# A change to a kernel

A Trainium2 kernel in raw Bass. Each change is traced through the code before it is run; then its result is given, and at the end why.

## The inputs

The reference program's inputs, by name, type and shape:

~~~text
x: float32 [128, 64, 384]
adj: float32 [128, 64, 64]
L0_gnn_W_left: float32 [2, 384, 384]
L0_gnn_W_right: float32 [2, 384, 384]
L0_gnn_W_lin: float32 [2, 384, 384]
L0_gnn_b_lin: float32 [2, 384]
L0_gnn_ln_a: float32 [2, 384]
L0_gnn_ln_b: float32 [2, 384]
L1_gnn_Wl: float32 [2, 384, 384]
L1_gnn_bl: float32 [2, 384]
L1_gnn_Ws: float32 [2, 384, 384]
L1_gnn_bs: float32 [2, 384]
L1_gnn_Wr: float32 [2, 384, 384]
L1_gnn_br: float32 [2, 384]
L1_gnn_ln_w: float32 [2, 384]
L1_gnn_ln_b: float32 [2, 384]
~~~

## The kernel

This version passes the check below. Parts that the changes do not touch are left out, as marked.

~~~python
import numpy as np
import concourse.bass as bass
from concourse import mybir
from contextlib import ExitStack
F32 = mybir.dt.float32
F32R = mybir.dt.float32r
ALU = mybir.AluOpType
ACT = mybir.ActivationFunctionType
AX = mybir.AxisListType
GRAPHS, NODES, D = 128, 64, 384
LAYERS = 2
P = 128
KC = D // P
GT = 4
GROUPS = GRAPHS * NODES // (GT * P)
PAIR = 2
STEPS = GROUPS // PAIR
INST = LAYERS * PAIR
# ... lines 19 to 21 left out
TEMPER = 1.0 / float(np.sqrt(D))
CROSS = -float(2.0 ** 100)
# ... lines 24 to 26 left out
        self.jobs, self.body, self.last = len(body), body, last
        self.ahead = body.index(head[0]) if head else len(body)
# ... lines 29 to 31 left out
        skips = [body.index(name) for name in skips]
# ... lines 33 to 42 left out
        order = self.last if isinstance(step, int) and step == STEPS - 1 else self.body
        return (step + 1) * self.jobs + (order.index(name) + 1)
    def drained(self, name, step):
        return self.done(name, step) + CREDIT
# ... lines 47 to 51 left out
def as_f32(ap):
    return ap.bitcast(F32)
# ... lines 54 to 60 left out
class Core:
    def __init__(self, nc, ctx, next_weights):
        def sb(name, shape, dt=F32):
            return ctx.enter_context(nc.sbuf_tensor("core_" + name, shape, dt))
        def sem(name):
            return ctx.enter_context(nc.semaphore("core_" + name))
        self.ident = sb("ident", [P, P])
        self.W = [[[sb(f"w{l}{m}{s}", [P, KC, D], F32R) for s in range(2)] for m in range(3)] for l in range(LAYERS)]
        self.X = [sb(f"x{g}", [P, GT, D]) for g in range(PAIR)]
# ... lines 70 to 76 stand in the diff
        self.next_x_in, self.next_a_in = sem("next_x_in"), sem("next_a_in")
        self.stored = [sem(f"stored{g}") for g in range(PAIR)]
        self.all_stored = (STEPS + 1) * 16
def network0(nc, core, x, x_t, adj, adj_t, w_left, w_right, w_lin_t, b_lin, ln_a, ln_b, out):
    def plan():
# ... lines 82 to 98 stand in the diff
        def sb(name, shape, dt=F32):
            return ctx.enter_context(nc.sbuf_tensor("n0_" + name, shape, dt))
        def sem(name):
            return ctx.enter_context(nc.semaphore("n0_" + name))
        ident, W, X, O, A, bank, ubank = core.ident, core.W, core.X, core.O, core.A, core.bank, core.ubank
        bias, gain, beta = (sb(n, [P, LAYERS, D]) for n in ("bias", "gain", "beta"))
# ... lines 105 to 107 left out
        HT = [[sb(f"ht{g}{s}", [P, KC, GT * P], F32R) for s in range(2)] for g in range(PAIR)]
        N = [sb(f"n{s}", [P, KC, 2, GT * P], F32R) for s in range(2)]
        HB = sb("hb", [P, SLOTS, D])
        HL = [sb(f"hl{s}", [P, GT, HLW], F32R) for s in range(2)]
        UM = [sb(f"um{k}", [P, 2, 2, P]) for k in range(2)]
        E = sb("e", [P, GT, P])
        PR = [sb(f"p{s}", [P, GT, P], F32R) for s in range(2)]
        half, mhalf = sb("half", [P, GT]), sb("mhalf", [P, GT])
        ST, MV = sb("st", [P, GT, 6]), sb("mv", [P, GT, 2])
        WS, SD, FC = sb("ws", [P, GT]), sb("sd", [P, GT]), sb("fc", [P, GT])
        ST2, MV2, VE = sb("st2", [P, GT, 6]), sb("mv2", [P, GT, 2]), sb("ve", [P, GT])
        RS, NB = ([sb(f"{n}{g}", [P, GT]) for g in range(PAIR)] for n in ("rs", "nb"))
        scratch, scratch2 = sb("scratch", [P, 8]), sb("scratch2", [P, 4, GT])
        raw = [sb(f"raw{i}", [P, KC, D]) for i in range(4)]
        stage = [r[:, :, :] for r in raw] + [o[:, 0:KC, :] for o in O]
        bank_full = sem("bank_full")
        drained = sem("drained")
# ... lines 125 to 127 left out
        ht_hi, n_hi = sem("ht_hi"), sem("n_hi")
        u_full, u_masked, u_added = sem("u_full"), sem("u_masked"), sem("u_added")
        e_done, p_done, p_hi, p_lo = sem("e_done"), sem("p_done"), sem("p_hi"), sem("p_lo")
# ... lines 131 to 133 left out
        v_done = sem("v_done")
        w_in = [[sem(f"w_in{m}{k}") for k in range(KC)] for m in range(len(stage))]
        c_in, w_hi, w_lo, zeroed, made = (sem(n) for n in ("c_in", "w_hi", "w_lo", "zeroed", "made"))
# ... lines 137 to 139 left out
        ag = adj.rearrange("(g t q) j i -> g q j t i", q=2, t=GT)
        atg = adj_t.rearrange("(g t q) i j -> g q i t j", q=2, t=GT)
# ... lines 142 to 147 stand in the diff
            def weight(m, k):
                sp.dma_start(stage[m][:, k], mats[m][0][k * P:(k + 1) * P]).then_inc(w_in[m][k], 16)
            def next_weight(i):
                sp.dma_start(raw[i % len(raw)][:, :, :], core.next_mats[i][0].rearrange("(k p) h -> p k h", p=P)).then_inc(core.next_w_in[i], 16)
# ... lines 152 to 221 left out
        def _(pe):
            pe.wait_ge(made, MADE)
            pe.wait_ge(bank_full, jobs.ahead)
            def start(name, it):
                pe.wait_ge(drained, jobs.free(name, it))
                return bank[jobs.bank_of[name]]
            def head(it, l, g):
                pe.wait_ge(o_ready, it * PAIR + g + 1)
                for c in range(KC):
                    ps = start(("T", l, g, c), it)
                    for t in range(GT):
                        last = pe.transpose(ps[:, t * P:(t + 1) * P], O[g][:, t, c * P:(c + 1) * P], ident[:, :])
                    last.then_inc(bank_full, 1)
# ... lines 235 to 241 stand in the diff
                    if i == 0:
                        if l == 0:
                            pe.wait_ge(xt_lo, (it * PAIR + g) * KC + k + 1)
                        else:
                            pe.wait_ge(drained, jobs.drained(("T", l, g, k), it))
                    if c == 0:
                        weight_ready(l, g, side, k)
# ... lines 249 to 255 stand in the diff
                for k in range(2):
                    pe.wait_ge(u_masked, n * 2 + (k + 1))
                    for t in range(2):
                        cols = slice((2 * k + t) * P, (2 * k + t + 1) * P)
                        for c in range(KC):
                            for j, (a, b) in enumerate(TERMS):
# ... lines 262 to 268 stand in the diff
                for c in range(KC):
# ... lines 270 to 305 stand in the diff
                _, l, kind = mats[m]
                act.wait_ge(w_in[m][k], 16)
                act.activation(W[l][kind][0][:, k, :], stage[m][:, k], ACT.Copy).then_inc(w_hi, 1)
            def next_weight(i):
# ... lines 310 to 314 left out
            def split_x(it, g, c):
                if not (isinstance(it, int) and it == 0):
                    act.wait_ge(bank_full, jobs.done(("H", LAYERS - 1, g, GT - 1), it - 1))
                act.wait_ge(xt_in[c], (it * PAIR + g + 1) * 16)
                act.activation(HT[g][0][:, c, :], F[:, c, :], ACT.Copy).then_inc(ht_hi, 1)
            def split_t(it, l, g):
                for c in range(KC):
                    name = ("T", l, g, c)
                    act.wait_ge(bank_full, jobs.done(name, it))
                    act.activation(HT[g][0][:, c, :], bank[jobs.bank_of[name]][:, :], ACT.Relu).then_inc(ht_hi, 1)
            def split_n(it, l, g):
                for i in range(2 * KC):
                    name = ("N", l, g, i)
                    act.wait_ge(bank_full, jobs.done(name, it))
                    act.activation(N[0][:, i % KC, i // KC, :], bank[jobs.bank_of[name]][:, :], ACT.Copy).then_inc(n_hi, 1)
            def exps(it, l, g):
                n = it * INST + (l * PAIR + g)
                for k in range(2):
                    act.wait_ge(u_added, n * 2 + (k + 1 + 2))
                    act.activation(E[:, 2 * k:2 * k + 2, :], E[:, 2 * k:2 * k + 2, :], ACT.Exp, scale=TEMPER).then_inc(e_done, 1)
            def split_p(it, l, g):
                n = it * INST + (l * PAIR + g)
                for k in range(2):
                    act.wait_ge(p_done, n * 2 + (k + 1 + 2))
                    act.activation(PR[0][:, 2 * k:2 * k + 2, :], E[:, 2 * k:2 * k + 2, :], ACT.Copy).then_inc(p_hi, 1)
            def split_h(it, l, g, t):
                act.wait_ge(drained, jobs.drained(("H", l, g, t), it))
                act.activation(HL[0][:, t, 0:D], HB[:, t % SLOTS, :], ACT.Copy).then_inc(hl_hi, 1)
            def normalise(it, g):
                act.wait_ge(nb_ready, it * PAIR + (g + 1))
                for t in range(GT):
                    ins = act.activation(O[g][:, t, :], O[g][:, t, :], ACT.Identity, bias=NB[g][:, t:t + 1], scale=RS[g][:, t:t + 1])
                ins.then_inc(o_out, 1)
            def body(it, first=False, last=False):
                for k in range(INST):
                    l, g = divmod(k, PAIR)
# ... lines 351 to 367 stand in the diff
                            for c in range(KC):
                                split_weight(m, c)
                    if k == 0 and not first:
                        normalise(it - 1, 1)
# ... lines 372 to 378 stand in the diff
            for m in range(1, HEAD_MATS):
                for c in range(KC):
                    split_weight(m, c)
            body(0, first=True)
# ... lines 383 to 389 stand in the diff
        def _(pool):
            identity(pool, ident, zeroed, made)
# ... lines 392 to 430 left out
            def split_h(it, l, g, t):
                pool.wait_ge(hl_hi, (it * INST + (l * PAIR + g)) * GT + (t + 1))
                pool.tensor_tensor(HL[1][:, t, 0:D], HB[:, t % SLOTS, :], as_f32(HL[0][:, t, 0:D]), ALU.subtract).then_inc(hl_lo, 1)
            def deviation(it, l, g):
                pool.wait_ge(var_ready, it * INST + (l * PAIR + g + 1))
                pool.tensor_tensor(SD[:, :], MV[:, :, 1], half[:, :], ALU.pow).then_inc(sd_ready, 1)
# ... lines 437 to 439 left out
            def body(it, first=False, last=False):
# ... lines 441 to 463 stand in the diff
                        masks(it, 1)
                    split_h(it, l, g, 3)
                    if k == INST - 1:
# ... lines 467 to 481 stand in the diff
                _, l, kind = mats[m]
                dve.wait_ge(w_hi, m * KC + k + 1)
                dve.tensor_tensor(W[l][kind][1][:, k, :], stage[m][:, k], as_f32(W[l][kind][0][:, k, :]), ALU.subtract).then_inc(w_lo, 1)
            def next_weight(i):
                _, l, m = core.next_mats[i]
                dve.wait_ge(core.next_w_hi, i + 1)
                dve.tensor_tensor(W[l][m][1][:, :, :], raw[i % len(raw)][:, :, :],
                                  as_f32(W[l][m][0][:, :, :]), ALU.subtract).then_inc(core.next_w_lo, 1)
            def split_x(it, g, c):
                dve.wait_ge(ht_hi, (it * INST + g) * KC + (c + 1))
                dve.tensor_tensor(HT[g][1][:, c, :], F[:, c, :], as_f32(HT[g][0][:, c, :]), ALU.subtract).then_inc(xt_lo, 1)
            dve.memset(scratch[:, 0:1], 0.0).then_inc(drained, CREDIT + jobs.ahead)
# ... lines 494 to 500 stand in the diff
                count[0] += 1
                ins.then_inc(v_done, 1)
                return count[0]
            def own(it, k):
                dve.wait_ge(v_done, it * V_STEPS + k)
            def full(name, it):
                dve.wait_ge(bank_full, jobs.done(name, it))
                return bank[jobs.bank_of[name]]
            def split_t(it, l, g):
                for c in range(KC):
                    ps = full(("T", l, g, c), it)
# ... lines 512 to 522 stand in the diff
                if l == 0:
                    dve.wait_ge(a_free[g], it + 1)
                for k in range(2):
                    dve.wait_ge(u_full, n * 2 + (k + 1))
# ... lines 527 to 537 stand in the diff
                    pair = (t0, t0 + 1)
# ... lines 539 to 546 stand in the diff
                        ins = dve.bn_aggr(MV[:, t, :], ST[:, t, :])
                        if t == GT - 1:
                            ins.then_inc(var_ready, 1)
                        else:
                            a[t] = step(ins)
                    for t in pair:
# ... lines 553 to 566 stand in the diff
                    if l == LAYERS - 1:
                        s[t] = step(ins)
# ... lines 569 to 580 left out
            def final_statistics(now, it, g, s):
# ... lines 582 to 592 left out
                dve.tensor_scalar(VE[:, :], MV2[:, :, 1], 1e-5, None, ALU.add).then_inc(var2_ready, 1)
            def minus_mean(it, g):
# ... lines 595 to 645 stand in the diff
                split_weight(0, c)
# ... lines 647 to 650 left out
            body(0, first=True)
            with dve.Fori(1, STEPS - 1, 1) as it:
# ... lines 653 to 665 stand in the diff
        order = []
        for k in range(INST):
            l, g = divmod(k, PAIR)
            nl, ng = following(k)
# ... lines 670 to 676 left out
    HEAD = [("T", 0, 0, c) for c in range(KC)]
    jobs = Plan(plan(False), plan(True), HEAD, skips=[("C", l, 0, 0) for l in range(LAYERS)])
    BT = 2
    SLOTS = 4
    ctx = ExitStack()
    with ctx:
        def sb(name, shape, dt=F32):
# ... lines 684 to 692 stand in the diff
        HT = [sb(f"ht{g}", [P, 2, KC, GT * P], F32R) for g in range(PAIR)]
# ... lines 694 to 701 stand in the diff
        ES, DG = sb("es", [P, GT, P]), sb("dg", [P, GT])
# ... lines 703 to 705 left out
        ST, MV = sb("st", [P, GT, 6]), sb("mv", [P, GT, 2])
        SS, DEN, D2, VV, FC = (sb(n, [P, GT]) for n in ("ss", "den", "d2", "vv", "fc"))
        ST2, MV2, VE = sb("st2", [P, GT, 6]), sb("mv2", [P, GT, 2]), sb("ve", [P, GT])
        RS, NB = ([sb(f"{n}{g}", [P, GT]) for g in range(PAIR)] for n in ("rs", "nb"))
        scratch, scratch2 = sb("scratch", [P, 12]), sb("scratch2", [P, 4, GT])
        bank_full = sem("bank_full")
# ... lines 712 to 730 stand in the diff
        block = ctx.enter_context(nc.Block())
# ... lines 732 to 761 left out
        def _(pe):
            pe.wait_ge(bank_full, jobs.ahead)
            def start(name, it):
                pe.wait_ge(drained, jobs.free(name, it))
                return bank[jobs.bank_of[name]]
            def head(it, l, g):
# ... lines 768 to 772 left out
                for c in range(KC):
# ... lines 774 to 777 left out
                    last.then_inc(bank_full, 1 + jobs.behind if before_loop else 1)
# ... lines 779 to 810 stand in the diff
                    for c in range(KC):
# ... lines 812 to 826 left out
            def body(it, last=False):
                for k in range(INST):
                    l, g = divmod(k, PAIR)
# ... lines 830 to 836 stand in the diff
                    project(it, l, g, 3, (UPPER,))
# ... lines 838 to 843 left out
                    if on:
                        scores(*ahead)
# ... lines 846 to 852 stand in the diff
            with pe.Fori(0, STEPS - 1, 1) as it:
# ... lines 854 to 856 left out
        def _(act):
            act.activation(identr[:, :], ident[:, :], ACT.Copy).then_inc(identr_made, 1)
            def split_t(it, l, g):
                for c in range(KC):
                    name, step = ("T", l, g, c), it - (l == 0 and g == 0)
                    act.wait_ge(bank_full, jobs.done(name, step))
# ... lines 863 to 885 stand in the diff
                    act.activation(HL[0][:, m, t, 0:D], HB[:, (2 * t + m) % SLOTS, :], ACT.Copy).then_inc(hl_hi, 1)
            def split_p(it, l, g):
                pl, pg = divmod((l * PAIR + g - 1) % INST, PAIR)
                act.wait_ge(em_done, it * INST + (l * PAIR + g + 2))
                act.wait_ge(bank_full, jobs.done(("C", pl, pg, GT - 1), it - (l == 0 and g == 0)))
                act.activation(PR[0][:, :, :, :], EM[:, :, :, :], ACT.Copy).then_inc(p_hi, 1)
# ... lines 892 to 896 left out
            def body(it, first=False, last=False):
                for k in range(INST):
# ... lines 899 to 906 left out
                    if on:
                        split_t(*ahead)
# ... lines 909 to 915 stand in the diff
                    if k == INST - 1:
# ... lines 917 to 923 stand in the diff
                body(it)
            body(STEPS - 1, last=True)
# ... lines 926 to 932 stand in the diff
            pool.wait_ge(made, 1)
            pool.memset(as_f32(HL[1][:, :, :, D:HLW]), 0.0)
# ... lines 935 to 952 left out
            def diagonal(it, l, g):
                n = it * INST + (l * PAIR + g)
# ... lines 955 to 961 stand in the diff
                pool.tensor_tensor(PR[1][:, :, :, :].rearrange("p s t i -> p (s t i)"), EM[:, :, :, :].rearrange("p s t i -> p (s t i)"),
                                   as_f32(PR[0][:, :, :, :]).rearrange("p s t i -> p (s t i)"), ALU.subtract).then_inc(p_lo, 1)
            def deviation(it, l, g):
                pool.wait_ge(var_ready, it * INST + (l * PAIR + g + 1))
                pool.tensor_tensor(FC[:, :], VV[:, :], mhalf[:, :], ALU.pow).then_inc(sd_ready, 1)
# ... lines 967 to 992 left out
        V_RESIDUAL = 4 * GT - 1
        V_STEPS = INST * (3 * GT + 2) + PAIR * V_RESIDUAL
        @block.vector
        def _(dve):
            dve.memset(scratch[:, 0:1], 0.0).then_inc(drained, CREDIT + jobs.ahead)
            for g in range(PAIR):
                dve.memset(scratch[:, 2 + g:3 + g], 0.0).then_inc(stored[g], 16)
            dve.memset(scratch[:, 4:5], 0.0).then_inc(dg_done, 1)
# ... lines 1001 to 1010 stand in the diff
                ins.then_inc(v_done, 1)
                return count[0]
            def own(it, k):
                dve.wait_ge(v_done, it * V_STEPS + k)
            def full(name, it):
                dve.wait_ge(bank_full, jobs.done(name, it))
                return bank[jobs.bank_of[name]]
            def split_t(it, l, g):
                for c in range(KC):
# ... lines 1020 to 1025 left out
                    else:
                        dve.scalar_tensor_tensor(lo, ps[:, :], 0.0, hi, ALU.max, ALU.subtract).then_inc(drained, 1)
# ... lines 1028 to 1043 stand in the diff
                    ps = full(("R", l, g, (t, m)), it)
                    if m == SELF:
# ... lines 1046 to 1050 left out
            def mask_exp(it, l, g):
                n = it * INST + (l * PAIR + g)
# ... lines 1053 to 1061 stand in the diff
                dve.tensor_reduce(DG[:, :], ES[:, :, :], AX.X, ALU.add).then_inc(dg_done, 1)
            def statistics(it, l, g):
# ... lines 1064 to 1121 left out
            def minus_mean(it, g):
                dve.wait_ge(rs_ready, it * PAIR + (g + 1))
                dve.scalar_tensor_tensor(NB[g][:, :], MV2[:, :, 0], -1.0, RS[g][:, :], ALU.mult, ALU.mult).then_inc(nb_ready, 1)
            def body(it, first=False, last=False):
                count[0] = V_RESIDUAL if first else 0
                for k in range(INST):
# ... lines 1128 to 1147 left out
                    if ended:
                        minus_mean(before, 1 - g)
# ... lines 1150 to 1156 stand in the diff
                dve.wait_ge(core.stored[g], core.all_stored)
            body(0, first=True)
# ... lines 1159 to 1170 left out
        core = Core(nc, ctx, (a["L1_gnn_Wl"], a["L1_gnn_Wr"], a["L1_gnn_Ws"]))
# ... lines 1172 to 1195 left out
~~~

## The check

Each version is built for the chip and then run in the instruction-level simulator with its race detector on. The run must end, and the outputs must be finite and agree with the reference within bounds. A version can fail by a data race, a semaphore race, a deadlock, NaN or inf, wrong values, a read of memory that it has not written, or a refusal by the build. The simulator fills memory that was never written with NaN and refuses most reads of bytes that still belong to an earlier tile. The race detector takes semaphore waits and drains, with what follows from them, as order. Queue order serves between TensorE's matmuls and transposes, except in the row-tile case below; on another engine it does not order a compute instruction's write after an earlier compute instruction's read, whatever the distance. It also counts as data races, when nothing orders them, two engines on one PSUM bank and 32-partition quadrant, reads included; two matmuls from different row tiles of one tiling mode into one bank and quadrant; and two Pool instructions in which different Q7 cores both read or both write the same 16 partitions, the cores being counted from each operand's start partition. A wait on an engine's compute instruction covers its earlier compute instructions. Most reads of SBUF or PSUM bytes last written under another tensor's name are refused, padding included.

## Change 1, to the kernel above

~~~diff
--- before.py
+++ after.py
@@ -70,7 +70,8 @@
         self.O = [sb(f"o{g}", [P, GT, D]) for g in range(PAIR)]
         self.A = [sb(f"a{g}", [P, GT, P]) for g in range(PAIR)]
         self.bank = [ctx.enter_context(nc.psum_tensor(f"core_bank{i}", [P, 512], F32)) for i in range(RING)]
-        self.ubank = [ctx.enter_context(nc.psum_tensor(f"core_u{i}", [P, 512], F32)) for i in range(PAIR)]
+        self.upair = ctx.enter_context(nc.psum_tensor("core_u", [P, PAIR, 512], F32))
+        self.ubank = [self.upair[:, i] for i in range(PAIR)]
         self.next_mats = [(next_weights[m][l], l, m) for l in range(LAYERS) for m in range(3)]
         self.next_w_in = [sem(f"next_w_in{m}") for m in range(len(self.next_mats))]
         self.next_w_hi, self.next_w_lo = sem("next_w_hi"), sem("next_w_lo")
@@ -82,17 +83,18 @@
         order = []
         for k in range(INST):
             l, g = divmod(k, PAIR)
-            pl, pg = divmod(k - 1, PAIR)
+            pl, pg = divmod((k - 1) % INST, PAIR)
             nl, ng = following(k)
             order += [("N", l, g, i) for i in range(KC)]
-            order += [("C", pl, pg, t) for t in range(GT)] if k else []
+            order += [("C", pl, pg, t) for t in range(GT)]
             order += [("N", l, g, i) for i in range(KC, 2 * KC)]
             order += [("H", l, g, t) for t in range(GT - 1)]
             order += [("T", nl, ng, c) for c in range(KC)] if nl else []
             order += [("H", l, g, GT - 1)]
-        order += [("C", LAYERS - 1, PAIR - 1, t) for t in range(GT)]
         return order
-    jobs = Plan(plan(), plan(), [], skips=[("H", *divmod(k, PAIR), 0) for k in range(INST)])
+    jobs = Plan(plan(), plan(), [], skips=[("N", *divmod(k, PAIR), 0) for k in range(INST)])
+    def combined(it, l, g):
+        return it + (l * PAIR + g == INST - 1)
     SLOTS = 4
     ctx = ExitStack()
     with ctx:
@@ -142,6 +144,7 @@
         LEFT, RIGHT, LIN = range(3)
         mats = [(w[l], l, kind) for l in range(LAYERS) for kind, w in ((LEFT, w_left), (RIGHT, w_right), (LIN, w_lin_t))]
         HEAD_MATS = len(mats) // LAYERS
+        NEXT_MATS = (range(0, 2), range(2, 3), range(3, len(core.next_mats)))
         block = ctx.enter_context(nc.Block())
         @block.sync
         def _(sp):
@@ -235,7 +238,7 @@
             def weight_ready(l, g, kind, k=KC - 1):
                 if g == 0:
                     pe.wait_ge(w_lo, (l * HEAD_MATS + kind) * KC + k + 1)
-            def project_scores(it, l, g, i):
+            def project_scores(it, l, g, i, absent=0):
                 side, c = i // KC, i % KC
                 ps = start(("N", l, g, i), it)
                 for k in range(KC):
@@ -249,7 +252,7 @@
                     for j, (a, b) in enumerate(TERMS):
                         last = pe.matmul(ps[:, :], lhsT=W[l][side][a][:, k, c * P:(c + 1) * P],
                                          rhs=HT[g][b][:, k, :], start=(k == 0 and j == 0), stop=(k == KC - 1 and j == 2))
-                last.then_inc(bank_full, 1)
+                last.then_inc(bank_full, 1 + absent)
             def scores(it, l, g):
                 n = it * INST + (l * PAIR + g)
                 pe.wait_ge(drained, jobs.drained(("N", l, g, 2 * KC - 1), it))
@@ -262,7 +265,7 @@
                                 last = pe.matmul(ubank[k][:, t * 2 * P:(t + 1) * 2 * P], lhsT=HT[g][a][:, c, cols],
                                                  rhs=N[b][:, c, :, cols], start=(c == 0 and j == 0), stop=(c == KC - 1 and j == 2))
                     last.then_inc(u_full, 1)
-            def project(it, l, g, t):
+            def project(it, l, g, t, absent=0):
                 ps = start(("H", l, g, t), it)
                 if t == 0:
                     weight_ready(l, g, LIN)
@@ -270,36 +273,39 @@
                     for j, (a, b) in enumerate(TERMS):
                         last = pe.matmul(ps[:, 0:D], lhsT=HT[g][a][:, c, t * P:(t + 1) * P],
                                          rhs=W[l][2][b][:, c, :], start=(c == 0 and j == 0), stop=(c == KC - 1 and j == 2))
-                last.then_inc(bank_full, 1)
+                last.then_inc(bank_full, 1 + absent)
             def combine(it, l, g):
                 n = it * INST + (l * PAIR + g)
                 for t in range(GT):
-                    ps = start(("C", l, g, t), it)
+                    ps = start(("C", l, g, t), combined(it, l, g))
                     pe.wait_ge(p_lo, n * 2 + (t // 2 + 1 + 2))
                     pe.wait_ge(hl_lo, n * GT + (t + 1 + SLOTS))
                     for j, (a, b) in enumerate(TERMS):
                         last = pe.matmul(ps[:, 0:HLW], lhsT=PR[a][:, t, :], rhs=HL[b][:, t, :], start=(j == 0), stop=(j == 2))
                     last.then_inc(bank_full, 1)
-            def body(it):
+            def body(it, first=False, last=False):
                 for k in range(INST):
                     l, g = divmod(k, PAIR)
                     nl, ng = following(k)
+                    none_before = first and k == 0
                     for i in range(KC):
-                        project_scores(it, l, g, i)
-                    if k:
-                        combine(it, *divmod(k - 1, PAIR))
+                        project_scores(it, l, g, i, GT if none_before and i == KC - 1 else 0)
+                    if not none_before:
+                        combine(it if k else it - 1, *divmod((k - 1) % INST, PAIR))
                     for i in range(KC, 2 * KC):
                         project_scores(it, l, g, i)
                     project(it, l, g, 0)
+                    project(it, l, g, 1)
                     scores(it, l, g)
-                    project(it, l, g, 1)
                     project(it, l, g, 2)
                     if nl:
                         head(it, nl, ng)
-                    project(it, l, g, 3)
-                combine(it, LAYERS - 1, PAIR - 1)
-            with pe.Fori(0, STEPS, 1) as it:
+                    project(it, l, g, 3, KC if last and k == INST - 1 else 0)
+            body(0, first=True)
+            with pe.Fori(1, STEPS - 1, 1) as it:
                 body(it)
+            body(STEPS - 1, last=True)
+            combine(STEPS - 1, LAYERS - 1, PAIR - 1)
         @block.scalar
         def _(act):
             def split_weight(m, k):
@@ -351,17 +357,15 @@
                     nl, ng = following(k)
                     split_n(it, l, g)
                     split_h(it, l, g, 0)
+                    split_h(it, l, g, 1)
+                    if not nl and not (k and last):
+                        for c in range(KC):
+                            split_x(it + (k == INST - 1), ng, c)
                     exps(it, l, g)
-                    split_h(it, l, g, 1)
                     split_h(it, l, g, 2)
                     if nl:
                         split_t(it, nl, ng)
-                        split_p(it, l, g)
-                    else:
-                        split_p(it, l, g)
-                        if not (k and last):
-                            for c in range(KC):
-                                split_x(it + (k == INST - 1), ng, c)
+                    split_p(it, l, g)
                     split_h(it, l, g, 3)
                     if k == 0 and first:
                         for m in range(HEAD_MATS, len(mats)):
@@ -372,7 +376,8 @@
                     if k == INST - 1:
                         normalise(it, 0)
                     if last and k >= PAIR:
-                        next_weight(k - PAIR)
+                        for i in NEXT_MATS[k - PAIR]:
+                            next_weight(i)
             for c in range(KC):
                 split_x(0, 0, c)
                 split_weight(0, c)
@@ -383,7 +388,7 @@
             with act.Fori(1, STEPS - 1, 1) as it:
                 body(it)
             body(STEPS - 1, last=True)
-            for i in range(PAIR, len(core.next_mats)):
+            for i in NEXT_MATS[PAIR]:
                 next_weight(i)
             normalise(STEPS - 1, 1)
         @block.gpsimd
@@ -441,23 +446,14 @@
                 for k in range(INST):
                     l, g = divmod(k, PAIR)
                     nl, ng = following(k)
-                    if k:
-                        deviation(it, *divmod(k - 1, PAIR))
-                    if k < INST - 1:
-                        split_h(it, l, g, 0)
+                    if k or not first:
+                        deviation(it if k else it - 1, *divmod((k - 1) % INST, PAIR))
+                    split_h(it, l, g, 0)
+                    split_h(it, l, g, 1)
                     add_scores(it, l, g)
-                    if k == INST - 1:
-                        split_h(it, l, g, 0)
-                    if k < INST - 1:
-                        split_h(it, l, g, 1)
                     mask_exp(it, l, g)
-                    if k == INST - 1:
-                        split_h(it, l, g, 1)
-                    else:
-                        split_h(it, l, g, 2)
+                    split_h(it, l, g, 2)
                     split_p(it, l, g)
-                    if k == INST - 1:
-                        split_h(it, l, g, 2)
                     if k == 0 and not first:
                         final_deviation(it - 1, 1)
                     if k == 0:
@@ -467,15 +463,15 @@
                         final_deviation(it, 0)
                         if not last:
                             masks(it + 1, 0)
-                        deviation(it, l, g)
             masks(0, 0)
             body(0, first=True)
             with pool.Fori(1, STEPS - 1, 1) as it:
                 body(it)
             body(STEPS - 1, last=True)
+            deviation(STEPS - 1, LAYERS - 1, PAIR - 1)
             final_deviation(STEPS - 1, 1)
-        V_FINISH, V_RESIDUAL = 2, 4 * GT - 1
-        V_STEPS = INST * (3 * GT - 1 + V_FINISH) + PAIR * V_RESIDUAL
+        V_STATISTICS, V_FINISH, V_RESIDUAL = 3 * GT - 1, 2, 4 * GT - 1
+        V_STEPS = INST * (V_STATISTICS + V_FINISH) + PAIR * V_RESIDUAL
         @block.vector
         def _(dve):
             def split_weight(m, k):
@@ -494,7 +490,7 @@
             dve.memset(scratch[:, 1:2], 0.0).then_inc(u_masked, 2)
             for g in range(PAIR):
                 dve.memset(scratch[:, 2 + g:3 + g], 0.0).then_inc(stored[g], 16)
-            dve.memset(scratch[:, 4:5], 0.0).then_inc(v_done, V_FINISH + V_RESIDUAL)
+            dve.memset(scratch[:, 4:5], 0.0).then_inc(v_done, V_STATISTICS + V_FINISH + V_RESIDUAL)
             dve.memset(scratch[:, 5:6], 0.0).then_inc(bank_full, jobs.ahead)
             count = [0]
             def step(ins):
@@ -512,11 +508,11 @@
                     dve.wait_ge(ht_hi, (it * INST + (l * PAIR + g)) * KC + (c + 1))
                     hi, lo = as_f32(HT[g][0][:, c, :]), HT[g][1][:, c, :]
                     dve.scalar_tensor_tensor(lo, ps[:, :], 0.0, hi, ALU.max, ALU.subtract).then_inc(drained, 1)
-            def split_n(it, l, g, i):
+            def split_n(it, l, g, i, absent=0):
                 ps = full(("N", l, g, i), it)
                 dve.wait_ge(n_hi, (it * INST + (l * PAIR + g)) * (2 * KC) + (i + 1))
                 dve.tensor_tensor(N[1][:, i % KC, i // KC, :], ps[:, :], as_f32(N[0][:, i % KC, i // KC, :]),
-                                  ALU.subtract).then_inc(drained, 1)
+                                  ALU.subtract).then_inc(drained, 1 + absent)
             def mask_scores(it, l, g):
                 n = it * INST + (l * PAIR + g)
                 dve.wait_ge(u_added, n * 2 + 2)
@@ -527,11 +523,11 @@
                     dve.tensor_tensor(UM[k][:, :, :, :].rearrange("p t s i -> p (t s i)"), ubank[k][:, :],
                                       SM[g][:, 2 * k:2 * k + 2, :, :].rearrange("p t s i -> p (t s i)"),
                                       ALU.mult).then_inc(u_masked, 1)
-            def add_bias(it, l, g, t):
+            def add_bias(it, l, g, t, absent=0):
                 ps = full(("H", l, g, t), it)
                 dve.wait_ge(hl_lo, (it * INST + (l * PAIR + g)) * GT + (t + 1))
-                dve.tensor_tensor(HB[:, t % SLOTS, :], ps[:, 0:D], bias[:, l, :], ALU.add).then_inc(drained, 1)
-            def statistics(it, l, g):
+                dve.tensor_tensor(HB[:, t % SLOTS, :], ps[:, 0:D], bias[:, l, :], ALU.add).then_inc(drained, 1 + absent)
+            def statistics(now, it, l, g):
                 if l == 0:
                     dve.wait_ge(stored[g], it * 16 + 16)
                 for t0 in range(0, GT, 2):
@@ -539,8 +535,8 @@
                     ps = {t: bank[jobs.bank_of["C", l, g, t]] for t in pair}
                     a = {}
                     for t in pair:
-                        s = step(dve.bn_stats(ST[:, t, :], full(("C", l, g, t), it)[:, 0:D]))
-                    own(it, s)
+                        s = step(dve.bn_stats(ST[:, t, :], full(("C", l, g, t), combined(it, l, g))[:, 0:D]))
+                    own(now, s)
                     for t in pair:
                         step(dve.tensor_scalar(WS[:, t:t + 1], ps[t][:, D:D + 1], 1e-10, 1e-3, ALU.add, ALU.mult))
                     for t in pair:
@@ -553,14 +549,14 @@
                         if t == GT - 1:
                             dve.wait_ge(var_ready, it * INST + (l * PAIR + g + 1))
                         else:
-                            own(it, a[t])
+                            own(now, a[t])
                         dve.scalar_tensor_tensor(O[g][:, t, :], ps[t][:, 0:D], MV[:, t, 0:1], gain[:, l, :],
                                                  ALU.subtract, ALU.mult).then_inc(drained, 1)
             def finish(now, it, l, g):
                 dve.wait_ge(sd_ready, it * INST + (l * PAIR + g + 1))
                 own(now, step(dve.scalar_tensor_tensor(FC[:, :], SD[:, :], float(np.sqrt(D / (D - 1.0))), WS[:, :], ALU.mult, ALU.add)))
                 own(now, step(dve.reciprocal(FC[:, :], FC[:, :])))
-                dve.wait_ge(drained, jobs.drained(("C", l, g, GT - 1), it))
+                dve.wait_ge(drained, jobs.drained(("C", l, g, GT - 1), combined(it, l, g)))
                 s = {}
                 for t in range(GT):
                     ins = dve.scalar_tensor_tensor(O[g][:, t, :], O[g][:, t, :], FC[:, t:t + 1], beta[:, l, :], ALU.mult, ALU.add)
@@ -595,51 +591,42 @@
                 dve.wait_ge(rs_ready, it * PAIR + (g + 1))
                 dve.scalar_tensor_tensor(NB[g][:, :], MV2[:, :, 0], -1.0, RS[g][:, :], ALU.mult, ALU.mult).then_inc(nb_ready, 1)
             def body(it, first=False, last=False):
-                count[0] = V_FINISH + V_RESIDUAL if first else 0
+                count[0] = V_STATISTICS + V_FINISH + V_RESIDUAL if first else 0
                 for k in range(INST):
                     l, g = divmod(k, PAIR)
                     nl, ng = following(k)
+                    none_before = first and k == 0
+                    before = (it if k else it - 1, *divmod((k - 1) % INST, PAIR))
                     ended = {}
-                    split_n(it, l, g, 0)
-                    if k == 0 and not first:
-                        ended = finish(it, it - 1, LAYERS - 1, 1)
-                    for i in range(1, KC):
-                        split_n(it, l, g, i)
-                    if k:
-                        statistics(it, *divmod(k - 1, PAIR))
+                    for i in range(KC):
+                        split_n(it, l, g, i, GT if none_before and i == KC - 1 else 0)
+                    if not none_before:
+                        statistics(it, *before)
                     for i in range(KC, 2 * KC):
                         split_n(it, l, g, i)
-                    if k:
-                        ended = finish(it, it, *divmod(k - 1, PAIR))
-                    if k < INST - 1:
-                        add_bias(it, l, g, 0)
-                    if ended and k == 0:
-                        final_statistics(it, it - 1, 1, ended)
-                    mask_scores(it, l, g)
-                    if k == INST - 1:
-                        add_bias(it, l, g, 0)
+                    if not none_before:
+                        ended = finish(it, *before)
+                    add_bias(it, l, g, 0)
                     add_bias(it, l, g, 1)
-                    add_bias(it, l, g, 2)
-                    if k == INST - 1:
-                        add_bias(it, l, g, 3)
-                    if ended and k:
-                        final_statistics(it, it, 0, ended)
-                    if nl:
-                        split_t(it, nl, ng)
-                    elif not (k and last):
+                    if not nl and not (k and last):
                         for c in range(KC):
                             split_x(it + (k == INST - 1), ng, c)
                     if ended:
-                        minus_mean(it if k else it - 1, 1 - g)
-                    if k < INST - 1:
-                        add_bias(it, l, g, 3)
-                    if k == 0 and first:
+                        final_statistics(it, before[0], before[2], ended)
+                    mask_scores(it, l, g)
+                    add_bias(it, l, g, 2)
+                    if nl:
+                        split_t(it, nl, ng)
+                    if ended:
+                        minus_mean(before[0], before[2])
+                    add_bias(it, l, g, 3, KC if last and k == INST - 1 else 0)
+                    if none_before:
                         for m in range(HEAD_MATS, len(mats)):
                             for c in range(KC):
                                 split_weight(m, c)
                     if last and k >= PAIR:
-                        next_weight(k - PAIR)
-                statistics(it, LAYERS - 1, 1)
+                        for i in NEXT_MATS[k - PAIR]:
+                            next_weight(i)
                 assert count[0] == V_STEPS, (count[0], V_STEPS)
             for c in range(KC):
                 split_x(0, 0, c)
@@ -653,13 +640,13 @@
                 body(it)
             body(STEPS - 1, last=True)
             count[0] = 0
-            next_weight(PAIR)
+            statistics(STEPS, STEPS - 1, LAYERS - 1, 1)
+            next_weight(NEXT_MATS[PAIR][0])
             ended = finish(STEPS, STEPS - 1, LAYERS - 1, 1)
-            next_weight(PAIR + 1)
+            next_weight(NEXT_MATS[PAIR][1])
             final_statistics(STEPS, STEPS - 1, 1, ended)
-            next_weight(PAIR + 2)
+            next_weight(NEXT_MATS[PAIR][2])
             minus_mean(STEPS - 1, 1)
-            next_weight(PAIR + 3)
 def network1(nc, core, x, adj_t, b_upper, b_self, b_lower, ln_w, ln_b, out):
     UPPER, LOWER, SELF = range(3)
     def plan(last):
@@ -684,9 +671,8 @@
             return ctx.enter_context(nc.sbuf_tensor("n1_" + name, shape, dt))
         def sem(name):
             return ctx.enter_context(nc.semaphore("n1_" + name))
-        ident, W, X, O, A, bank, ubank = core.ident, core.W, core.X, core.O, core.A, core.bank, core.ubank
-        identr, ones = sb("identr", [P, P], F32R), sb("ones", [P, P], F32R)
-        cross = sb("cross", [P, BT, 2, P], F32R)
+        ident, W, X, O, A, bank = core.ident, core.W, core.X, core.O, core.A, core.bank
+        identr = sb("identr", [P, P], F32R)
         bias = sb("bias", [P, LAYERS, 3, D])
         gain, beta = (sb(n, [P, LAYERS, D]) for n in ("gain", "beta"))
         AM = [sb(f"am{g}", [P, 3, GT, P]) for g in range(PAIR)]
@@ -694,8 +680,7 @@
         HB = sb("hb", [P, SLOTS, D])
         HL = [sb(f"hl{s}", [P, 2, GT, HLW], F32R) for s in range(2)]
         HS = sb("hs", [P, GT, D])
-        MX, NM, NT = sb("mx", [P, GT]), sb("nm", [P, GT], F32R), sb("nt", [P, GT])
-        SH = sb("sh", [P, GT, P], F32R)
+        MX, NT = sb("mx", [P, GT]), sb("nt", [P, GT])
         HLO = sb("hlo", [P, GT, P], F32R)
         E = sb("e", [P, GT, P])
         EM = sb("em", [P, 2, GT, P])
@@ -712,19 +697,19 @@
         drained = sem("drained")
         x_in, a_in = [core.next_x_in, sem("x_in1")], [core.next_a_in, sem("a_in1")]
         x_free, a_free, stored = ([sem(f"{n}{g}") for g in range(PAIR)] for n in ("x_free", "a_free", "stored"))
-        ht_hi, u_parts, hlo_done, u_full, u_shifted, z_done = (
-            sem(n) for n in ("ht_hi", "u_parts", "hlo_done", "u_full", "u_shifted", "z_done"))
-        shift_ready, e_done, em_done, es_done, dg_done, p_hi, p_lo = (
-            sem(n) for n in ("shift_ready", "e_done", "em_done", "es_done", "dg_done", "p_hi", "p_lo"))
+        ht_hi, u_parts, hlo_done, u_full, z_done, et_full = (
+            sem(n) for n in ("ht_hi", "u_parts", "hlo_done", "u_full", "z_done", "et_full"))
+        em_done, es_done, dg_done, p_hi, p_lo = (
+            sem(n) for n in ("em_done", "es_done", "dg_done", "p_hi", "p_lo"))
         hl_hi, hl_lo = sem("hl_hi"), sem("hl_lo")
         var_ready, sd_ready, o_ready, var2_ready, rs_ready, nb_ready, o_out = (
             sem(n) for n in ("var_ready", "sd_ready", "o_ready", "var2_ready", "rs_ready", "nb_ready", "o_out"))
-        mx_done, nm_done, bias_ready, den_done = (sem(n) for n in ("mx_done", "nm_done", "bias_ready", "den_done"))
+        mx_done, bias_ready, den_done = (sem(n) for n in ("mx_done", "bias_ready", "den_done"))
         v_done = sem("v_done")
         c_in, made = sem("c_in"), sem("made")
         identr_made, cross_made = sem("identr_made"), sem("cross_made")
-        def score(b, part=0):
-            return ubank[b][:, :].rearrange("p (t s i) -> p s t i", t=BT, s=2)[:, part]
+        both = core.upair[:, :, :].rearrange("p b (t s) -> p (b t) s", t=BT)
+        high, low = both[:, :, 0:P], both[:, :, P:2 * P]
         xg = x.rearrange("(g t p) d -> g p t d", p=P, t=GT)
         og = out.rearrange("(g t p) d -> g p t d", p=P, t=GT)
         atg = adj_t.rearrange("(g t q) i j -> g q i t j", q=2, t=GT)
@@ -779,32 +764,26 @@
             def score_parts(it, l, g):
                 for c in range(KC):
                     pe.wait_ge(drained, jobs.drained(("T", l, g, c), it - (l == 0 and g == 0)))
-                    for b in range(GT // BT):
-                        if c == 0:
-                            pe.matmul(ubank[b][:, :], lhsT=identr[:, :], rhs=cross[:, :, :, :].rearrange("p t s i -> p (t s i)"),
-                                      start=True, stop=True)
-                        for t in range(b * BT, (b + 1) * BT):
-                            cols = slice(t * P, (t + 1) * P)
-                            last = pe.matmul(ubank[b][:, t % BT * 2 * P:(t % BT + 1) * 2 * P], lhsT=HT[g][:, 0, c, cols],
-                                             rhs=HT[g][:, :, c, cols], start=False, stop=(c == KC - 1), skip_group_check=True)
+                    for t in range(GT):
+                        cols = slice(t * P, (t + 1) * P)
+                        last = pe.matmul(both[:, t], lhsT=HT[g][:, 0, c, cols], rhs=HT[g][:, :, c, cols],
+                                         start=(c == 0 and t % BT == 0), stop=(c == KC - 1), skip_group_check=True)
                 last.then_inc(u_parts, 1)
             def scores(it, l, g):
                 pe.wait_ge(hlo_done, it * INST + (l * PAIR + g + 1))
                 for b in range(GT // BT):
-                    pe.matmul(score(b), lhsT=identr[:, :], rhs=HLO[:, b * BT:(b + 1) * BT, :],
+                    tiles = slice(b * BT, (b + 1) * BT)
+                    pe.matmul(high[:, tiles], lhsT=identr[:, :], rhs=HLO[:, tiles, :],
                               start=False, stop=True, skip_group_check=True)
                     for t in range(b * BT, (b + 1) * BT):
-                        last = pe.matmul(score(b)[:, t % BT, :], lhsT=HLO[:, t, :], rhs=identr[:, :],
+                        last = pe.matmul(high[:, t], lhsT=HLO[:, t, :], rhs=identr[:, :],
                                          start=False, stop=True, skip_group_check=True)
                 last.then_inc(u_full, 1)
-            def shift(it, l, g):
-                n = it * INST + (l * PAIR + g)
-                pe.wait_ge(shift_ready, n + 1)
-                pe.wait_ge(z_done, n + 1)
-                for b in range(GT // BT):
-                    last = pe.matmul(score(b), lhsT=ones[:, :], rhs=SH[:, b * BT:(b + 1) * BT, :],
-                                     start=False, stop=True, skip_group_check=True)
-                last.then_inc(u_shifted, 1)
+            def turn(it, l, g):
+                pe.wait_ge(z_done, it * INST + (l * PAIR + g + 1))
+                for t in range(GT):
+                    last = pe.transpose(high[:, t], E[:, t, :], ident[:, :])
+                last.then_inc(et_full, 1)
             def project(it, l, g, t, which=(UPPER, LOWER, SELF)):
                 for m in which:
                     ps = start(("R", l, g, (t, m)), it)
@@ -830,7 +809,7 @@
                     ahead = (it + (k == INST - 1), *following(k))
                     on = not (last and k == INST - 1)
                     project(it, l, g, 0, (UPPER,))
-                    shift(it, l, g)
+                    turn(it, l, g)
                     project(it, l, g, 0, (LOWER, SELF))
                     project(it, l, g, 1)
                     project(it, l, g, 2)
@@ -846,7 +825,7 @@
                     combine(it, l, g, range(1, GT))
             head(0, 0, 0)
             pe.wait_ge(identr_made, 1)
-            pe.wait_ge(cross_made, 2)
+            pe.wait_ge(cross_made, 1)
             score_parts(0, 0, 0)
             scores(0, 0, 0)
             pe.wait_ge(made, 1)
@@ -863,23 +842,18 @@
                     act.activation(HT[g][:, 0, c, :], bank[jobs.bank_of[name]][:, :], ACT.Relu if l else ACT.Copy).then_inc(ht_hi, 1)
             def copy_hlo(it, l, g):
                 act.wait_ge(u_parts, it * INST + (l * PAIR + g + 1))
-                for b in range(GT // BT):
-                    ins = act.activation(HLO[:, b * BT:(b + 1) * BT, :], score(b, 1), ACT.Copy)
+                for q in range(2):
+                    own = slice(q * NODES, (q + 1) * NODES)
+                    ins = act.activation(HLO[own, :, own], low[own, :, own], ACT.Copy)
                 ins.then_inc(hlo_done, 1)
-            def row_sums(it, l, g):
+            def exps(it, l, g):
                 n = it * INST + (l * PAIR + g)
                 act.wait_ge(es_done, n + 1)
                 act.wait_ge(bias_ready, n + 1)
                 for t in range(GT):
-                    ins = act.activation(E[:, t, :], score(t // BT)[:, t % BT, :], ACT.Exp, scale=TEMPER, bias=NT[:, t:t + 1],
+                    ins = act.activation(E[:, t, :], high[:, t], ACT.Exp, scale=TEMPER, bias=NT[:, t:t + 1],
                                          accum_out=Z[g][:, t:t + 1])
                 ins.then_inc(z_done, 1)
-            def exps(it, l, g):
-                n = it * INST + (l * PAIR + g)
-                act.wait_ge(u_shifted, n + 1)
-                for b in range(GT // BT):
-                    ins = act.activation(E[:, b * BT:(b + 1) * BT, :], score(b), ACT.Exp, scale=TEMPER)
-                ins.then_inc(e_done, 1)
             def split_r(it, l, g, t, which=(UPPER, LOWER)):
                 for m in which:
                     act.wait_ge(drained, jobs.drained(("R", l, g, (t, m)), it))
@@ -909,7 +883,6 @@
                     split_r(it, l, g, 3, (LOWER,))
                     if on:
                         copy_hlo(*ahead)
-                        row_sums(*ahead)
                         exps(*ahead)
                     if k == 0 and not first:
                         normalise(it - 1, 1)
@@ -917,7 +890,6 @@
                         normalise(it, 0)
             split_t(0, 0, 0)
             copy_hlo(0, 0, 0)
-            row_sums(0, 0, 0)
             exps(0, 0, 0)
             body(0, first=True)
             with act.Fori(1, STEPS - 1, 1) as it:
@@ -926,7 +898,6 @@
             normalise(STEPS - 1, 1)
         @block.gpsimd
         def _(pool):
-            pool.memset(as_f32(ones[:, :]), 1.0)
             pool.memset(scratch2[:, 0, :], 0.0).then_inc(p_lo, 1)
             pool.memset(scratch2[:, 1, :], 0.0).then_inc(es_done, 1)
             pool.memset(mhalf[:, :], -0.5).then_inc(made, 1)
@@ -955,7 +926,7 @@
                 if l == 0:
                     pool.wait_ge(a_free[g], it + 1)
                 pool.wait_ge(dg_done, n + 1)
-                pool.wait_ge(e_done, n + 1)
+                pool.wait_ge(z_done, n + 1)
                 pool.tensor_tensor(ES[:, :, :], E[:, :, :], AM[g][:, 2], ALU.mult).then_inc(es_done, 1)
             def split_p(it, l, g):
                 pool.wait_ge(p_hi, it * INST + (l * PAIR + g + 1))
@@ -1001,10 +972,8 @@
             dve.memset(scratch[:, 5:6], 0.0).then_inc(em_done, 1)
             dve.memset(scratch[:, 8:9], 0.0).then_inc(v_done, V_RESIDUAL)
             dve.memset(scratch[:, 9:10], 0.0).then_inc(bank_full, jobs.ahead)
-            dve.memset(as_f32(cross[:, :, :, :]), 0.0).then_inc(cross_made, 1)
-            dve.wait_ge(cross_made, 1)
-            dve.memset(as_f32(cross[0:NODES, :, 0, NODES:P]), CROSS)
-            dve.memset(as_f32(cross[NODES:P, :, 0, 0:NODES]), CROSS).then_inc(cross_made, 1)
+            dve.memset(as_f32(HLO[0:NODES, :, NODES:P]), CROSS)
+            dve.memset(as_f32(HLO[NODES:P, :, 0:NODES]), CROSS).then_inc(cross_made, 1)
             count = [0]
             def step(ins):
                 count[0] += 1
@@ -1028,16 +997,9 @@
             def maxima(it, l, g):
                 n = it * INST + (l * PAIR + g)
                 dve.wait_ge(u_full, n + 1)
-                for b in range(GT // BT):
-                    ins = dve.tensor_reduce(MX[:, b * BT:(b + 1) * BT], score(b), AX.X, ALU.max)
-                ins.then_inc(mx_done, 1)
+                dve.tensor_reduce(MX[:, :], high, AX.X, ALU.max).then_inc(mx_done, 1)
                 dve.wait_ge(mx_done, n + 1)
-                dve.tensor_scalar(NM[:, :], MX[:, :], -1.0, None, ALU.mult).then_inc(nm_done, 1)
-                dve.wait_ge(nm_done, n + 1)
-                dve.tensor_scalar(NT[:, :], as_f32(NM[:, :]), TEMPER, None, ALU.mult).then_inc(bias_ready, 1)
-                for t in range(GT):
-                    ins = dve.tensor_scalar(SH[:, t, :], ident[:, :], as_f32(NM[:, t:t + 1]), None, ALU.mult)
-                ins.then_inc(shift_ready, 1)
+                dve.tensor_scalar(NT[:, :], MX[:, :], -TEMPER, None, ALU.mult).then_inc(bias_ready, 1)
             def add_bias(it, l, g, t, which=(UPPER, LOWER, SELF)):
                 n = it * INST + (l * PAIR + g)
                 for m in which:
@@ -1053,9 +1015,9 @@
                 if l == 0:
                     dve.wait_ge(a_free[g], it + 1)
                 dve.wait_ge(p_lo, n + 1)
-                dve.wait_ge(e_done, n + 1)
+                dve.wait_ge(et_full, n + 1)
                 for side in (UPPER, LOWER):
-                    ins = dve.tensor_tensor(EM[:, side], E[:, :, :], AM[g][:, side], ALU.mult)
+                    ins = dve.tensor_tensor(EM[:, side], high, AM[g][:, side], ALU.mult)
                 ins.then_inc(em_done, 1)
             def diagonal(it, l, g):
                 dve.wait_ge(es_done, it * INST + (l * PAIR + g + 2))
@@ -1150,7 +1112,6 @@
                     statistics(it, l, g)
                 assert count[0] == V_STEPS, (count[0], V_STEPS)
             split_t(0, 0, 0)
-            dve.wait_ge(made, 1)
             maxima(0, 0, 0)
             dve.wait_ge(c_in, 16 * 5 * LAYERS)
             for g in range(PAIR):
~~~

### Trace

1. Hunks in order.
 - Core: the two `ubank` tensors become views of one `upair` [P, 2, 512].
 - network0 plan: the C jobs of the previous instance always sit after N0-2; the skips move to N0; `combined` is new.
 - network0 PE: `absent` increments on `bank_full`, project 1 before scores, body split into first, loop and last.
 - network0 ACT: split_h 1 and split_x before exps, split_p after split_t.
 - network0 Pool: deviation(previous) first, one order of split_h for all k.
 - network0 DVE: `absent` increments on `drained`, `v_done` credit 28, a new body order in which minus_mean always precedes add_bias 3.
 - network1: `cross`, `ones`, `SH` and `NM` go; HLO cross blocks hold CROSS; `turn` transposes E into `high`; `e_done` becomes `z_done` or `et_full`; the DVE wait on `made` goes.

2. PSUM. `upair` is 2 × 2 KiB per partition, and each `self.upair[:, i]` is one bank, as before. `both` has strides 512 and 256 and merges to four blocks of 256, so `high[:, tiles]` stays in one bank. No matmul crosses a bank.

3. Plan counts. With INST=4 the N jobs are 24, C 16 and H 16. T comes at k=1 and k=2 (following has l=1), 6 jobs. The total is 62 before and after, with four skips before and after.
 Are the absent jobs counted right? At it=0 N2 adds 1+4 to `bank_full`, giving 62+7, and N3's done value is 62+8. On DVE `split_n(..., 2)` adds 5 to `drained`. At the end H3 adds 1+3 for the missing N0-2, and C(1,1) then sits at index 3 of step STEPS, which `combined` gives. These agree.

4. `v_done`. V_STEPS = 4·13 + 2·15 = 82. The first body starts at 11+2+15 = 28 and adds three statistics (33), three finishes (6) and one residual (15), which makes 82. A middle body adds 44+8+30 = 82. The tail counts from 0 at now=STEPS. The assert holds.

5. Drain order. DVE does N0-2, C, N3-5, H0, H1, H2, T, H3. The plan gives H0-2, T, H3, which matches.

6. network0 waits at k=0 of a middle trip. DVE runs finish(it-1,1,1), add_bias 0 and 1, split_x, final_statistics, mask_scores, add_bias 2, minus_mean, add_bias 3. Pool runs deviation, split_h 0 and 1, add_scores, mask_exp, split_h 2, split_p, then `final_deviation(it - 1, 1)`, and only afterwards masks and split_h 3.
 Does minus_mean's `rs_ready` arrive? final_deviation sits before split_h 3 on Pool, so it does not need add_bias 3. Its predecessors need add_bias 2, mask_scores and the ACT work before split_h 3, all issued earlier. This instance proceeds.

7. The same question at k=1 and k=2. The previous instance has l=0, and finish fills `s` only under `if l == LAYERS - 1`, so `ended` is empty and minus_mean is not called. Nothing blocks here.

8. The same question at k=3, first met at it=0. before = (0,1,0), so finish returns a filled `s` and `ended` is true. DVE issues `final_statistics(it, before[0], before[2], ended)`, mask_scores, add_bias 2, split_t (none, nl=0), then `minus_mean(before[0], before[2])`, and then `add_bias(it, l, g, 3, ...)`.
 minus_mean begins with `dve.wait_ge(rs_ready, it * PAIR + (g + 1))`, that is `rs_ready` ≥ 1 for it=0, g=0. RS for (0,0) belongs to Pool's `final_deviation(it, 0)`; its body is among the left-out lines, but no printed ACT function makes RS, and DVE only gives `var2_ready` and takes `rs_ready`.
 Pool's printed order for k=3 is `split_p(it, l, g)`, then `split_h(it, l, g, 3)`, then `if k == INST - 1:` with `final_deviation(it, 0)` inside. So split_h 3 comes first, unlike k=0.

9. Following split_h 3 back. Pool waits `hl_hi` ≥ (0·4+3)·4+4 = 16. The sixteenth increment is ACT's `split_h(it, l, g, 3)`, which waits `jobs.drained(("H", 1, 1, 3), it)`. That count is reached only by the `then_inc(drained, 1 + absent)` of DVE's add_bias(…, 3), which is queued behind minus_mean.
 The cycle is DVE minus_mean → Pool final_deviation → Pool split_h 3 → ACT split_h 3 → DVE add_bias 3 → DVE minus_mean. The Trainium skill states that VectorE, ScalarE and GpSimdE queues are strict FIFO, so no member can pass the one before it.

10. Could a credit break the cycle? A head start in `rs_ready` would let NB be computed from RS before its pow. The removed lines show how the cycle was avoided: `if k == INST - 1: add_bias(it, l, g, 3)` stood before final_statistics and minus_mean, and only `if k < INST - 1` placed it after. That distinction is gone, while Pool's `final_deviation(it, 0)` still follows split_h 3. Could another increment raise `drained` to H3's count? H3 is the last job of the step, and later DVE drains are also behind minus_mean. Nothing printed opens it.

11. network1, briefly. HLO's cross blocks are written by DVE before `cross_made` and copy_hlo writes only the diagonal blocks; HLO plus its transpose gives -2^101 there, and exp gives 0. E is read by Pool (`es_done`) and by PE turn, which precedes the scores that lead to the next `bias_ready`, so exps rewrites E in order. `start` on t%2==0 clears each bank once, and t odd overwrites on clear bits. EM takes one PSUM input, which is legal. Whether mask_exp precedes the next split_t on DVE stands in left-out lines. network0 runs first in any case.

12. Weighing. The counts and the network1 rewrite hold as far as printed. The wait cycle of steps 8 and 9 is met on every schedule in the first body of network0, at k=3, before any output of that step could be compared. The forecast is a deadlock.

Verdict before the run: it deadlocks (chance of passing: 4 in 100).

### Result

The version deadlocked.

~~~text
DeadlockException: Deadlock detected!
simulate(): machine quiescent with 13 timeline(s) still parked — deadlock:
  Core 0: DVE waits for PL, PL waits for ACT, ACT waits for DVE.
  The program has branches, so an instruction said to be still to come may never run.
  Core 0: DVE is stuck at I-4096 (TensorScalarPtr, kernel.py:592): n0_rs_ready (Sem141) is 0 and must be >= 1. PL I-3400 (TensorTensor, kernel.py:444) would add 1, but comes 1 instruction after I-3398, where PL is stuck; 5 more instructions would add to it.
  Core 0: PL is stuck at I-3398 (TensorTensor, kernel.py:438): n0_hl_hi (Sem135) is 15 and must be >= 16. ACT I-2810 (Activation, kernel.py:348) would
~~~

## Trying a fix

Steps 8 and 9 found this fault: DVE waits in `minus_mean` for `n0_rs_ready` 1 (0 reached), Pool in `split_h` for `n0_hl_hi` 16 (15 reached); the ACT line is cut. The repair puts `minus_mean` behind `add_bias` 3, still one order for every `k`.

~~~diff
--- before.py
+++ after.py
@@ -618,7 +618,7 @@
                     if nl:
                         split_t(it, nl, ng)
+                    add_bias(it, l, g, 3, KC if last and k == INST - 1 else 0)
                     if ended:
                         minus_mean(before[0], before[2])
-                    add_bias(it, l, g, 3, KC if last and k == INST - 1 else 0)
                     if none_before:
                         for m in range(HEAD_MATS, len(mats)):
~~~

`add_bias` 3 now drains H3 before DVE waits for `rs_ready`, so ACT and Pool pass their `split_h` 3 and Pool reaches `final_deviation`. ACT's `normalise` stands after `split_h` 3 in any case. `minus_mean` touches neither `drained` nor `v_done`, so no count moves. The risk is a second fault so far hidden, in the reordered `split_x` and its left-out loads, or in network1, which this run never showed to the end. Chance of passing: 81 in 100.

The patched version passed the check.

The pass confirms that the wait cycle is gone and that no second fault lay behind it in network0 or network1, in the simulator; the patched version was not run on a chip. The patch cures the fault. It gives up the place before `add_bias` 3 at k=0 too, where nothing was stuck. The code shows another place on Pool, `final_deviation(it, 0)` ahead of `split_h` 3, as at k=0.

## Why change 1 failed

The deciding rule is the Trainium skill's strict FIFO of the ScalarE, VectorE and GpSimdE queues, together with the semaphore counts in the code: a wait holds back everything behind it, the producer of what it waits for included.

Before the change, Pool had the same order at k=3. What protected it was DVE's `if k == INST - 1: add_bias(it, l, g, 3)` ahead of minus_mean. A chip would hang too (not run).

The trace in hindsight. The forecast of a deadlock was right, and steps 8 and 9 decided it. Step 8 rested on the left-out body of final_deviation; the message confirms that an instruction of Pool just behind the stuck split_h would raise `rs_ready`. Step 10's question of a credit in `rs_ready` is settled too, since the value is 0. Step 11 left the order of mask_exp and split_t in network1 open; the patched version's pass settles it for the simulator only.

To carry over. When a change reorders instructions on one in-order engine, for instance by merging special-case orders, check in every case, the removed one included, that each wait's producer on the other engines does not stand behind work that needs an instruction placed after that wait on the first engine.
